# A change to a kernel

A Trainium2 kernel in Tile. Each change is traced through the code before it is run; then its result is given, and at the end why.

## The inputs

The reference program's inputs, by name, type and shape:

~~~text
x: float32 [64, 32, 256]
ctx_1024: float32 [64, 257, 256]
mask_BxS2_bk0: bool [64, 257]
L0_xattn_rms_scale: float32 [256]
L0_xattn_q_w: float32 [4, 256, 64]
L0_xattn_kv_w: float32 [2, 1, 256, 64]
L0_xattn_out_w: float32 [4, 64, 256]
L0_attn_Wq: float32 [256, 256]
L0_attn_Wk: float32 [256, 256]
L0_attn_Wv: float32 [256, 256]
L0_attn_Wo: float32 [256, 256]
L0_attn_qn_w: float32 [16]
L0_attn_kn_w: float32 [16]
L0_ffn_Wg: float32 [256, 8]
L0_ffn_W1: float32 [8, 256, 512]
L0_ffn_W2: float32 [8, 512, 256]
L1_xattn_Wq_c: float32 [256, 256]
L1_xattn_bq_c: float32 [256]
L1_xattn_Wk_s: float32 [256, 256]
L1_xattn_bk_s: float32 [256]
L1_xattn_Wv_s: float32 [256, 256]
L1_xattn_bv_s: float32 [256]
L1_xattn_Wq_s: float32 [256, 256]
L1_xattn_bq_s: float32 [256]
L1_xattn_Wk_c: float32 [256, 256]
L1_xattn_bk_c: float32 [256]
L1_xattn_Wv_c: float32 [256, 256]
L1_xattn_bv_c: float32 [256]
L1_xattn_Wg: float32 [256, 512]
L1_xattn_bg: float32 [256]
L1_attn_Q_w: float32 [16, 256, 64]
L1_attn_Q_b: float32 [16, 64]
L1_attn_K_w: float32 [16, 256, 64]
L1_attn_K_b: float32 [16, 64]
L1_attn_V_w: float32 [16, 256, 64]
L1_attn_V_b: float32 [16, 64]
L1_attn_O_w: float32 [16, 64, 256]
L1_attn_O_b: float32 [256]
L1_ffn_Wr: float32 [256, 8]
L1_ffn_br: float32 [8]
L1_ffn_W_up: float32 [4, 256, 682]
L1_ffn_b_up: float32 [4, 682]
L1_ffn_W_down: float32 [8, 682, 256]
L1_ffn_b_down: float32 [8, 256]
L2_xattn_tab_g: float32 [256]
L2_xattn_tab_b: float32 [256]
L2_xattn_vid_g: float32 [256]
L2_xattn_vid_b: float32 [256]
L2_xattn_Wq: float32 [256, 768]
L2_xattn_Wk: float32 [256, 768]
L2_xattn_Wv: float32 [256, 768]
L2_xattn_q_g: float32 [768]
L2_xattn_q_b: float32 [768]
L2_xattn_k_g: float32 [768]
L2_xattn_k_b: float32 [768]
L2_xattn_Wo: float32 [768, 256]
L2_xattn_bo: float32 [256]
L2_attn_norm_g: float32 [256]
L2_attn_norm_b: float32 [256]
L2_attn_Wq: float32 [256, 1024]
L2_attn_Wkv: float32 [256, 2048]
L2_attn_q_scale: float32 [64]
L2_attn_k_scale: float32 [64]
L2_attn_null_kv: float32 [16, 4, 64]
L2_attn_Wout: float32 [1024, 256]
L2_ffn_w1_w: float32 [1024, 256]
L2_ffn_w1_s: float32 [1024]
L2_ffn_w2_w: float32 [1024, 256]
L2_ffn_w2_s: float32 [1024]
L2_ffn_h1_w: float32 [1024, 1024]
L2_ffn_h1_s: float32 [1024]
L2_ffn_h2_w: float32 [1024, 1024]
L2_ffn_h2_s: float32 [1024]
L2_ffn_w3_w: float32 [256, 1024]
L2_ffn_w3_s: float32 [256]
L3_xattn_Wq: float32 [256, 256]
L3_xattn_bq: float32 [256]
L3_xattn_Wk: float32 [256, 256]
L3_xattn_bk: float32 [256]
L3_xattn_Wv: float32 [256, 256]
L3_xattn_bv: float32 [256]
L3_xattn_Wo: float32 [256, 256]
L3_xattn_bo: float32 [256]
L3_attn_Wq: float32 [1024, 256]
L3_attn_Wk: float32 [1024, 256]
L3_attn_Wv: float32 [1024, 256]
L3_attn_Wo: float32 [256, 1024]
L3_attn_bo: float32 [256]
L3_ffn_packed_weight: int32 [16384]
L3_ffn_weight_scale: float32 [1]
L3_ffn_bias: float32 [256]
~~~

## The kernel

This version passes the check below. Parts that the changes do not touch are left out, as marked.

~~~python
import math
from contextlib import ExitStack, contextmanager
import numpy as np
import concourse.bass as bass
import concourse.tile as tile
from concourse import mybir
from concourse.masks import make_identity
F32 = mybir.dt.float32
I32 = mybir.dt.int32
U8 = mybir.dt.uint8
U32 = mybir.dt.uint32
AF = mybir.ActivationFunctionType
# ... lines 13 to 15 left out
B, T, S, D = 64, 32, 257, 256
NT = B * T // 128
# ... lines 18 to 23 left out
LN_EPS = 1e-5
# ... lines 25 to 29 left out
SLOTS = 23
RSQRT_SEED = 0x5F3759DF
N_SLOTS = 7
# ... lines 33 to 132 left out
def _routing():
    k, n = np.arange(128)[:, None], np.arange(128)[None, :]
    before = (k < n).astype(np.float32)
    tiles = ((n > k) & ((n - k) % 8 == 0)).astype(np.float32)
# ... lines 137 to 139 left out
    slot = np.broadcast_to(np.arange(SLOTS, dtype=np.float32), (128, SLOTS))
# ... lines 141 to 143 left out
def _host(i):
# ... lines 145 to 149 left out
    lo, hi, _ = _interp()
# ... lines 151 to 233 left out
def skewed(bodies):
    waiting = [g if isinstance(g, tuple) else (k, g) for k, g in enumerate(bodies)]
    waiting.sort(key=lambda g: g[0])
    step = waiting[0][0]
    live = []
    while waiting or live:
        while waiting and waiting[0][0] == step:
            live.append(waiting.pop(0)[1])
        live = [g for g in live if next(g, "end") != "end"]
        step += 1
class Perceiver:
    def __init__(self, ctx, tc, a):
# ... lines 246 to 249 left out
        self.wpool = ctx.enter_context(tc.tile_pool(name="weights", bufs=N_SLOTS))
# ... lines 251 to 260 left out
        self.ctx_st = self.sb(self.const, [128, 2 * B, 6], "ctx_st")
        self.ctx_st_x = self.sb(self.const, [B, 1, 6], "ctx_st_x")
        self.k_wT = self.sb(self.const, [128, 6, D], "k_wT")
# ... lines 264 to 266 left out
        dram = ctx.enter_context(tc.tile_pool(name="rows_d", bufs=1, space=bass.MemoryType.DRAM))
# ... lines 268 to 274 left out
    def as_written(self, *engines):
        nc = self.nc
        block = nc.cur_bb
        first = block.bb.instructions[-1]
        yield
        assert nc.cur_bb is block
        traced = block.bb.instructions
        start = next(k for k in reversed(range(len(traced))) if traced[k] is first) + 1
        engines = [e.engine for e in engines]
        last = {}
        for ins in traced[start:]:
            if ins.engine not in engines:
                continue
            if ins.engine in last:
                self.tc.add_manual_dep(
                    ins,
                    last[ins.engine].name,
                    mybir.DependencyInfo(mybir.DependencyClass.NoSync, mybir.DependencyReason.DATA),
                    reason="as_written",
                )
            last[ins.engine] = ins
    def sb(self, pool, shape, tag, dtype=F32, bufs=None):
        self.n_tiles += 1
        return pool.tile(shape, dtype, tag=tag, name=f"{tag}_{self.n_tiles}", bufs=bufs)
    def weight(self, src, k=None):
# ... lines 300 to 309 left out
    def col(self, name, c=0, n=1):
        at = COL[name][0] + c
        return self.cols[:, at : at + n]
    def table(self, name):
        at, n = CON[name]
# ... lines 315 to 331 left out
        for _ in range(4):
# ... lines 333 to 337 left out
    def normalized(self, pool, src, tag, eps=LN_EPS, out=None):
        nc = self.nc
        p, n = src.shape
        st = self.sb(pool, [p, 6], "ln_st")
        nc.vector.bn_stats(st, src)
        mv = self.sb(pool, [p, 2], "ln_mv")
        nc.vector.bn_aggr(mv, st)
        r = self.rsqrt(pool, mv[:, 1:2], eps, "ln_r")
        if out is None:
            out = self.sb(pool, [p, n], tag)
        nc.vector.tensor_scalar(out, src, mv[:, 0:1], r, ALU.subtract, ALU.mult)
        return out
    def transposed(self, ps, src, tag, n=2):
# ... lines 351 to 354 left out
    def mm(self, out, pairs):
        last = len(pairs) - 1
        for j, (l, r) in enumerate(pairs):
            self.nc.tensor.matmul(out, lhsT=l, rhs=r, start=j == 0, stop=j == last)
# ... lines 359 to 361 left out
    def layer_input(self, pool, ps, i, tag):
        n = self.normalized(pool, self.x[:, i, :], "n")
        pt = self.transposed(ps, n, tag)
        nT = self.sb(pool, [128, 2, 128], "nT")
# ... lines 366 to 370 left out
        src = self.a["ctx"][b]
# ... lines 372 to 380 left out
    def softmax_257(self, pool, src, scale=1.0, mx=None):
# ... lines 382 to 396 left out
    def keys_first(self, pool, ps, e, tag="pt"):
# ... lines 398 to 420 left out
    def mean_square(self, pool, st, tag):
        nc = self.nc
        p, n, _ = st.shape
# ... lines 424 to 433 left out
    def l0_xattn(self):
# ... lines 435 to 437 left out
        with ExitStack() as st:
            one = st.enter_context(tc.tile_pool(name="l0x_1", bufs=1))
            dram = st.enter_context(tc.tile_pool(name="l0x_d", bufs=1, space=bass.MemoryType.DRAM))
# ... lines 441 to 468 left out
            s1 = self.sb(one, [128, 2], "s1")
# ... lines 470 to 541 left out
            def queries(i):
# ... lines 543 to 558 left out
                nT = self.sb(pool, [128, 2, 128], "nT")
# ... lines 560 to 575 left out
            def context(n):
# ... lines 577 to 583 left out
                for c in range(2):
                    m = 2 * n + c
                    py = self.sb(ps, [128, D + 1 + 64], "y", bufs=3)
# ... lines 587 to 627 left out
                py = self.sb(ps, [128, D], "m", bufs=2)
# ... lines 629 to 636 left out
    def l0_attn(self):
# ... lines 638 to 640 left out
        with ExitStack() as st:
# ... lines 642 to 662 left out
            def turned(i):
                pt = self.sb(ps, [128, 2, 128], "m")
                self.transposed_into(pt, t_n[i], 2)
                nT = self.sb(pool, [128, 2, 128], "nT")
                nc.scalar.copy(nT, pt)
                t_nT[i] = nT
            def projected(i):
                nT, v = t_nT[i], vs[i % 4]
# ... lines 671 to 692 left out
            def heads_first(i):
# ... lines 694 to 697 left out
                for hh in range(2):
                    nc.scalar.activation(
# ... lines 700 to 702 left out
                        scale=kw[:, hh : hh + 1],
# ... lines 704 to 747 left out
            def output(i):
                py = self.sb(ps, [128, D], "o")
                self.mm(py, [(t_o[i][:, k, :], wo[:, k, :]) for k in range(4)])
                nc.vector.tensor_tensor(self.x[:, i, :], self.x[:, i, :], py, ALU.add)
# ... lines 752 to 772 left out
    def heads_softmax(self, pool, src, bd, scale, plus=0.0):
# ... lines 774 to 782 left out
        nc.scalar.activation(e, e, AF.Exp, scale=scale)
# ... lines 784 to 791 left out
    def routing_tables(self, one):
# ... lines 793 to 796 left out
        before = self.sb(one, [128, 264], "rt_before", BF16)
# ... lines 798 to 804 left out
        return dict(
# ... lines 806 to 810 left out
            slot=t[:, 328 : 328 + SLOTS],
# ... lines 812 to 814 left out
    def probabilities(self, one, pool, ps, wr, br, rows):
        nc = self.nc
        pl = self.sb(ps, [128, NT, 8], "l", bufs=1)
        for i in range(NT):
            self.normalized(pool, self.x[:, i, :], "n", out=rows[:, i, 0:D])
            pt = self.transposed(ps, rows[:, i, 0:D], "m")
            nT = self.sb(pool, [128, 2, 128], "nT")
# ... lines 822 to 852 left out
                [(tab["before"], masks[:, j].rearrange("p i e -> p (i e)")), (t, tab["tiles"])],
# ... lines 854 to 858 left out
        at = self.sb(pool, [128, 8], "pl_at", I32)
# ... lines 860 to 880 left out
        above = self.sb(one, [128, 8], "pl_above")
# ... lines 882 to 892 left out
    def l0_ffn(self):
        nc, tc, a = self.nc, self.tc, self.a
        wg = self.weight(a["l0f_wg"], 2)
        with ExitStack() as st:
            one = st.enter_context(tc.tile_pool(name="l0f_1", bufs=1))
            dram = st.enter_context(tc.tile_pool(name="l0f_d", bufs=1, space=bass.MemoryType.DRAM))
# ... lines 899 to 909 left out
            with tc.tile_pool(name="l0r", bufs=3) as pool:
# ... lines 911 to 938 left out
            at = self.sb(one, [128, NT, 8], "at")
# ... lines 940 to 948 left out
            with tc.tile_pool(name="l2r", bufs=1) as rows:
# ... lines 950 to 952 left out
            nc.vector.tensor_tensor(past, bcast(end[0:1], 1, SLOTS), bcast(tab["slot"][0:1], 2, 8), ALU.is_le)
# ... lines 954 to 960 left out
            w1 = w[:, :, 0:1024].rearrange("p e (k f) -> p e k f", k=2)
            w2 = w[:, :, 1024:2048].rearrange("p e (k f) -> p e k f", k=4)
            for s in range(SLOTS):
# ... lines 964 to 967 left out
                xT = self.sb(pool, [128, 2, 128], "nT")
# ... lines 969 to 976 left out
                py = self.sb(ps, [128, D], "y")
# ... lines 978 to 989 left out
    def l1_xattn(self):
# ... lines 991 to 996 left out
        with ExitStack() as st:
# ... lines 998 to 1003 left out
            def product(dst, u, v):
                for o in range(2):
                    pp = self.sb(ps, [128, D], "m")
                    self.mm(pp, [(u[:, k, o * 128 : (o + 1) * 128], v[:, k, :]) for k in range(2)])
                    nc.vector.tensor_copy(dst[:, o, :], pp)
# ... lines 1009 to 1021 left out
            A = self.sb(one, [128, 2, D], "A")
# ... lines 1023 to 1026 left out
            Bm = self.sb(one, [128, 2, D], "B")
# ... lines 1028 to 1046 left out
            def body(i):
# ... lines 1048 to 1074 left out
                n, nT = self.layer_input(pool, ps, i, "m")
# ... lines 1076 to 1082 left out
                pb = self.sb(ps, [128, 1], "m")
# ... lines 1084 to 1102 left out
                for side in range(2):
                    for k in range(2):
                        for b in range(NB):
                            q = slice(b * T, (b + 1) * T)
                            at = slice(side * 128 + b * T, side * 128 + (b + 1) * T)
                            nc.tensor.matmul(
                                ps2[q, side, :], lhsT=qs[:, k, at], rhs=nT[:, k, q], start=k == 0, stop=k == 1
# ... lines 1110 to 1113 left out
                nc.vector.tensor_tensor(m2, m2, sh, ALU.subtract)
                e2 = self.sb(pool, [128, 2, T], "e2")
                nc.vector.tensor_tensor(e2, ps2, bcast(m2, 2, T), ALU.subtract)
                nc.scalar.activation(e2, e2, AF.Exp, scale=1.0 / 16)
# ... lines 1118 to 1122 left out
                nc.scalar.copy(eT, pe)
                s2 = self.sb(pool, [128, 2], "s2")
                nc.vector.tensor_reduce(s2, e2, AX.X, ALU.add)
                nc.vector.reciprocal(s2, s2)
                nc.vector.tensor_tensor(s2, s2, wtab, ALU.mult)
                p2 = self.sb(pool, [128, T], "p2")
                nc.vector.tensor_scalar(p2, e2[:, 0, :], s2[:, 0:1], None, ALU.mult)
                nc.vector.scalar_tensor_tensor(p2, e2[:, 1, :], s2[:, 1:2], p2, ALU.mult, ALU.add)
                bd = bds[i % 2]
                for b in range(NB):
                    q = slice(b * T, (b + 1) * T)
                    nc.vector.transpose(bd[q, b, :], p2[q])
                pu = self.sb(ps, [128, D], "m")
                for c in range(2):
                    for b in range(NB):
                        q = slice(b * T, (b + 1) * T)
# ... lines 1139 to 1147 left out
                nc.scalar.copy(wT, pw)
# ... lines 1149 to 1151 left out
                nc.scalar.copy(uT, puT)
                py = self.sb(ps, [128, 2, D], "m")
                for k in range(2):
                    nc.tensor.matmul(
                        py.rearrange("p a n -> p (a n)"),
# ... lines 1157 to 1161 left out
                for k in range(2):
                    nc.tensor.matmul(py[:, 1, :], lhsT=wT[:, k, :], rhs=VC[:, k, 1, :], start=False, stop=k == 1)
# ... lines 1164 to 1166 left out
                nc.vector.tensor_tensor(z, py[:, 1, :], bg, ALU.add)
                nc.scalar.activation(z, z, AF.Tanh, scale=0.5)
                c2s = self.sb(pool, [128, D], "c2s")
                nc.vector.tensor_tensor(c2s, py[:, 0, :], bvs, ALU.add)
                s2c = self.sb(pool, [128, D], "s2c")
                nc.vector.tensor_tensor(s2c, pz, bvc, ALU.add)
                nc.gpsimd.tensor_tensor(c2s, c2s, s2c, ALU.subtract)
# ... lines 1174 to 1178 left out
    def attn64(self, name, w, biases, rows, masked, plus):
# ... lines 1180 to 1182 left out
        G = 2
        with ExitStack() as st:
# ... lines 1185 to 1189 left out
            NG = NT // G
            nTs, qks, vs, pos = {}, {}, {}, {}
            def rows_of(g):
                return [self.normalized(pool, self.x[:, G * g + j, :], f"n{j}") for j in range(G)]
            def turned(g, ns):
                nT = self.sb(pool, [128, 2, G * 128], "nTg")
                for j in range(G):
                    pt = self.transposed(ps, ns[j], "m")
                    nc.scalar.copy(nT[:, :, j * 128 : (j + 1) * 128], pt)
                nTs[g] = nT
            def projected(g, k):
                wt = (wq, wk)[k]
                t = self.sb(pool, [128, 8, G * 128], "qk"[k])
                for c in range(8):
                    pp = self.sb(ps, [128, G * 128], "m")
                    self.mm(pp, [(wt[:, kk, c * 128 : (c + 1) * 128], nTs[g][:, kk, :]) for kk in range(2)])
                    if biases:
                        nc.scalar.activation(t[:, c, :], pp, AF.Identity, bias=self.col(biases[k], c))
                    else:
                        nc.scalar.copy(t[:, c, :], pp)
                qks[g, k] = t
            def value_rows(g, j):
                v = self.sb(pool, [128, 1024], "v", bufs=4)
                for hf in range(2):
                    pv = self.sb(ps, [128, 512], "m")
                    f = slice(hf * 512, (hf + 1) * 512)
                    self.mm(pv, [(nTs[g][:, k, j * 128 : (j + 1) * 128], wv[:, k, f]) for k in range(2)])
                    nc.scalar.copy(v[:, f], pv)
                vs[g, j] = v
            def scores(g, j):
                qT, kT = qks[g, 0], qks[g, 1]
                psc = self.sb(ps, [128, 2, 512], "s", bufs=1)
                for c in range(8):
                    for b in range(NB):
                        q = slice(b * T, (b + 1) * T)
                        at = slice(j * 128 + b * T, j * 128 + (b + 1) * T)
                        for hh in range(2):
                            r = slice(64 * hh, 64 * hh + 64)
# ... lines 1228 to 1240 left out
            def weighted(g, j):
                v, bd = vs[g, j], bds[j]
                po = self.sb(ps, [128, 8, 128], "o", bufs=1)
                for h in range(16):
                    r = slice(64 * (h % 2), 64 * (h % 2) + 64)
# ... lines 1246 to 1249 left out
                if biases:
                    nc.vector.tensor_tensor(oT, po, bcast(self.col(biases[2], 0, 8), 2, 128), ALU.add)
                else:
                    nc.scalar.copy(oT, po)
                pos[g, j] = oT
            def output(g, j):
                i, oT = G * g + j, pos[g, j]
                py = self.sb(ps, [128, D], "m")
                self.mm(py, [(oT[:, c, :], wo[:, c, :]) for c in range(8)])
                xi = self.x[:, i, :]
                nc.gpsimd.tensor_tensor(xi, xi, bo, ALU.add)
                nc.vector.tensor_tensor(xi, xi, py, ALU.add)
            turned(0, rows_of(0))
            projected(0, 0)
            ns = rows_of(1)
# ... lines 1265 to 1267 left out
            turned(1, ns)
            for g in range(NG):
                more = g + 1 < NG
                scores(g, 0)
                if more:
                    projected(g + 1, 0)
                scores(g, 1)
                if g + 2 < NG:
                    ns = rows_of(g + 2)
                if more:
                    projected(g + 1, 1)
                weighted(g, 0)
                if more:
                    value_rows(g + 1, 0)
                output(g, 0)
                weighted(g, 1)
                if more:
                    value_rows(g + 1, 1)
                if g + 2 < NG:
                    turned(g + 2, ns)
                output(g, 1)
# ... lines 1289 to 1292 left out
    def l1_ffn(self):
# ... lines 1294 to 1297 left out
        with ExitStack() as st:
            one = st.enter_context(tc.tile_pool(name="l1f_1", bufs=1))
            dram = st.enter_context(tc.tile_pool(name="l1f_d", bufs=1, space=bass.MemoryType.DRAM))
# ... lines 1301 to 1309 left out
            sums = self.sb(dram, [NT * 128, D], "sums")
            nc.scalar.dma_start(sums.rearrange("(i p) f -> p i f", p=128), self.x)
# ... lines 1312 to 1336 left out
            for e in range(8):
                if e % 2 == 0:
                    up = self.weight(a["l1f_up"][e // 2], 2)
                t = self.sb(self.wpool, [128, 2048], "w")
# ... lines 1341 to 1345 left out
                for hf in range(2):
# ... lines 1347 to 1351 left out
                    nc.scalar.copy(xT[:, :, hf * 128 : (hf + 1) * 128], pt)
                    gs.append(g)
                mT = self.sb(pool, [128, 6, 256], "mT", bufs=2)
                for c, m in FC:
                    ph = self.sb(ps, [128, 256], "h")
                    self.mm(ph[:m], [(up[:, k, c * 128 : c * 128 + m], xT[:, k, :]) for k in range(2)])
                    nc.scalar.activation(
                        mT[:m, c, :], ph[:m], AF.Silu, bias=self.col("L1_ffn_b_up", 6 * (e // 2) + c)[:m]
                    )
                for hf in range(2):
                    py = self.sb(ps, [128, D], "y")
                    self.mm(
                        py,
# ... lines 1365 to 1368 left out
                    nc.vector.tensor_scalar(y, py, gs[hf][:, D + e : D + e + 1], None, ALU.mult)
                    nc.gpsimd.indirect_dma_start(
                        sums,
# ... lines 1372 to 1376 left out
            for i in range(NT):
                nc.sync.dma_start(self.x[:, i, :], sums[i * 128 : (i + 1) * 128, :])
    def l2_keys_map(self, one, ps, wk):
        nc = self.nc
        g, bt = self.col("L2_xattn_tab_g", 0, 2), self.col("L2_xattn_tab_b", 0, 2)
# ... lines 1382 to 1384 left out
        for k in range(2):
            nc.vector.tensor_scalar(wk[:, k, :], wk[:, k, :], mean[:, k : k + 1], None, ALU.subtract)
        gb = self.sb(one, [128, 2], "k_gb")
        nc.vector.tensor_tensor(gb, g, bt, ALU.subtract)
        nc.vector.tensor_scalar(gb, gb, 1.0 / D, None, ALU.mult)
        wt = self.sb(one, [128, 2, 768], "k_w")
        for hf in range(2):
            f = slice(hf * 384, (hf + 1) * 384)
            pr = self.sb(ps, [128, 384], "m", bufs=2)
            self.mm(pr, [(gb[:, k : k + 1].to_broadcast([128, 128]), wk[:, k, f]) for k in range(2)])
            for k in range(2):
                nc.vector.scalar_tensor_tensor(
                    wt[:, k, f], wk[:, k, f], g[:, k : k + 1], pr, ALU.mult, ALU.subtract
                )
        yield
        wT = self.k_wT
        for c in range(6):
# ... lines 1402 to 1406 left out
            nc.scalar.copy(wT[:, c, :], pt)
        yield
        q = self.sb(one, [128, 2, D], "k_q")
        for k in range(2):
            pq = self.sb(ps, [128, D], "m", bufs=2)
            self.mm(pq, [(wT[:, c, k * 128 : (k + 1) * 128], wT[:, c, :]) for c in range(6)])
            nc.scalar.copy(q[:, k, :], pq)
# ... lines 1414 to 1423 left out
        nc.vector.tensor_scalar(mr, mr, tot, None, ALU.subtract)
        for k in range(2):
            nc.vector.scalar_tensor_tensor(
                qm[:, k, 0:D], q[:, k, :], mr[:, k : k + 1], pc, ALU.subtract, ALU.subtract
# ... lines 1428 to 1432 left out
    def l2_row_scales(self, one, st, qa, qb, tot, tag):
# ... lines 1434 to 1436 left out
        sb = lambda t: self.sb(one, [p, n], tag + t)
# ... lines 1438 to 1440 left out
        v.tensor_tensor(d, st[:, :, 1], st[:, :, 4], ALU.subtract)
# ... lines 1442 to 1453 left out
        ab = self.sb(one, [p, 2, n], tag + "ab")
        v.tensor_tensor(ab[:, 0, :], rk, rc, ALU.mult)
        v.tensor_tensor(d, ab[:, 0, :], m, ALU.mult)
        v.tensor_tensor(ab[:, 1, :], rk, d, ALU.subtract)
        return m, rc, ab
    def l2_rows(self, one, ps):
# ... lines 1460 to 1464 left out
        m_, rc_, ab = self.l2_row_scales(one, self.ctx_st, self.k_qa, self.k_qb, self.k_tot, "s_")
        nc.vector.tensor_copy(self.c_mean.rearrange("p b c -> p (b c)"), m_)
        nc.vector.tensor_copy(self.c_rc.rearrange("p b c -> p (b c)"), rc_)
        pa = self.sb(ps, [B, 2, 2, 128], "m")
        t = self.sb(one, [128, 2, 2, B], "r_abc")
        nc.vector.tensor_copy(t, ab.rearrange("p j (b c) -> p c j b", c=2))
        for j in range(2):
            for c in range(2):
                nc.tensor.transpose(pa[:, c, j, :], t[:, c, j, :], self.ident)
        abT = self.sb(one, [B, 2, 2, 128], "r_abT")
        nc.scalar.copy(abT, pa)
# ... lines 1476 to 1486 left out
        nc.vector.tensor_scalar(xr, xr, xm, xrc, ALU.subtract, ALU.mult)
# ... lines 1488 to 1491 left out
    def l2_xattn(self):
# ... lines 1493 to 1496 left out
        with ExitStack() as st:
            one = st.enter_context(tc.tile_pool(name="l2x_1", bufs=1))
            dram = st.enter_context(tc.tile_pool(name="l2x_d", bufs=1, space=bass.MemoryType.DRAM))
            abd, mean, rc, nxT, wT = self.abd, self.c_mean, self.c_rc, self.nxT, self.k_wT
# ... lines 1501 to 1505 left out
            for j, n in enumerate(("q_g", "q_b")):
                nc.vector.scalar_tensor_tensor(
                    qg[:, 6 * j : 6 * j + 6],
                    self.col("L2_xattn_" + n, 0, 6),
                    0.125,
                    self.col("L2_xattn_k_g", 0, 6),
# ... lines 1512 to 1517 left out
            with ExitStack() as st1:
# ... lines 1519 to 1533 left out
                pb = self.sb(ps, [128, 6], "m")
                for f in range(6):
                    self.mm(
                        pb[:, f : f + 1],
                        [
                            (wv[:, k, f * 128 : (f + 1) * 128], self.col("L2_xattn_tab_b", k))
# ... lines 1540 to 1542 left out
                nc.vector.tensor_copy(bvp, pb)
                for k in range(2):
                    nc.vector.tensor_scalar(
                        wv[:, k, :], wv[:, k, :], self.col("L2_xattn_tab_g", k), None, ALU.mult
# ... lines 1547 to 1551 left out
            t_n, t_q, t_u, t_o, t_c, t_s, t_p = ({} for _ in range(7))
            def row_values():
# ... lines 1554 to 1557 left out
                nc.scalar.copy(vx, pv)
                for hs in range(0, 12, 2):
                    t = self.sb(pool, [B, 2, D], "nv", bufs=1)
                    for h in range(hs, hs + 2):
                        r = slice(64 * (h % 2), 64 * (h % 2) + 64)
                        pn = self.sb(ps, [B, D], "m")
                        self.mm(pn, [(vx[r, h // 2, :], wo[r, h // 2, :])])
                        if h % 2:
                            nc.scalar.copy(t[:, h - hs, :], pn)
                        else:
                            nc.vector.tensor_copy(t[:, h - hs, :], pn)
                    nc.sync.dma_start(nvd[:, hs : hs + 2, :], t)
# ... lines 1570 to 1573 left out
            def scaled(out, src, mr):
                nc.vector.tensor_scalar(out, src, mr[0][:, 0:1], mr[1], ALU.subtract, ALU.mult)
# ... lines 1576 to 1589 left out
            def turned(i):
                pt = self.transposed(ps, t_n[i], "m")
                nT = self.sb(pool, [128, 2, 128], "nT")
                for k in range(2):
                    nc.scalar.activation(
                        nT[:, k, :],
                        pt[:, k, :],
                        AF.Identity,
                        bias=self.col("L2_xattn_vid_b", k),
                        scale=self.col("L2_xattn_vid_g", k),
                    )
                t_n[i] = nT
            def projected(i):
                pqs = []
                bs = self.sb(pool, [128, 2, 6], "w_bs")
                for hf in range(2):
                    pq = self.sb(ps, [128, 384], "m")
                    f = slice(hf * 384, (hf + 1) * 384)
                    self.mm(pq, [(t_n[i][:, k, :], wq[:, k, f]) for k in range(2)])
                    nc.vector.bn_stats(bs[:, hf, :], pq)
                    pqs.append(pq)
# ... lines 1611 to 1634 left out
            def heads_first(i):
                q = t_q[i][0]
                q2 = self.sb(pool, [128, 6, 128], "q2", bufs=1)
                for tr in range(2):
                    pqT = self.transposed(ps, q[:, tr * 384 : (tr + 1) * 384], "m", 3)
                    for ff in range(3):
                        f = 3 * tr + ff
                        nc.scalar.activation(
# ... lines 1643 to 1646 left out
                            scale=qg[:, f : f + 1],
                        )
                t_q[i] = q2
            def folded(i):
                q2 = t_q[i]
                ut = self.sb(pool, [128, 2, NB, 12, T], "ut")
                for tr in range(2):
                    for k in range(2):
                        pus = [self.sb(ps, [128, 3, 128], "m") for _ in range(2)]
                        for ff in range(3):
                            f = 3 * tr + ff
                            for hh in range(2):
                                r = slice(64 * hh, 64 * hh + 64)
# ... lines 1660 to 1663 left out
                        for hh in range(2):
                            dst = ut[:, k, :, 6 * tr + hh : 6 * tr + 6 : 2, :].rearrange("p b h t -> p h b t")
                            src = pus[hh].rearrange("p h (b t) -> p h b t", b=NB)
                            if hh:
                                nc.scalar.copy(dst, src)
                            else:
                                nc.vector.tensor_copy(dst, src)
# ... lines 1671 to 1693 left out
            def output(i):
                py = self.sb(ps, [128, D], "m")
                self.mm(
                    py, [(es[i % 2], nvs[i % 2])] + [(t_o[i][:, f, :], wo[:, f, :]) for f in range(6)]
                )
                xi = self.x[:, i, :]
                nc.gpsimd.tensor_tensor(xi, xi, bo, ALU.add)
                nc.vector.tensor_tensor(xi, xi, py, ALU.add)
            def loaded(b):
# ... lines 1703 to 1706 left out
                ab = self.sb(pool, [128, 2, S], "ab", bufs=3)
                nc.sync.dma_start(ab, abd[b : b + 1].to_broadcast([128, 2, S]))
                t_c[b] = ct, cT, ab
            def rows_scaled(b):
                ct, cT, ab = t_c[b]
                nc.gpsimd.tensor_tensor(cT, cT, bcast(ab[:, 0, :], 1, 2), ALU.mult)
                nc.gpsimd.tensor_tensor(cT, cT, bcast(ab[:, 1, :], 1, 2), ALU.add)
# ... lines 1714 to 1717 left out
            def scores(b):
# ... lines 1719 to 1723 left out
                for g in range(3):
# ... lines 1725 to 1733 left out
                    pss.append(psc)
                bi = self.sb(pool, [128, 3], "bi")
                nc.vector.tensor_tensor(bi, nm, zz[:, bl, :], ALU.subtract)
# ... lines 1737 to 1749 left out
            def rows_first(b):
# ... lines 1751 to 1754 left out
                for c in range(P2):
# ... lines 1756 to 1758 left out
                    if c:
                        nc.scalar.copy(pT[:, c], pp)
# ... lines 1761 to 1763 left out
                if bl == NB - 1:
# ... lines 1765 to 1767 left out
                    nc.scalar.copy(e, pe)
# ... lines 1769 to 1774 left out
            def sums(b):
                i, bl = b // NB, b % NB
                uo, cn, pT = t_u[i][1], t_c[b][1], t_p[b]
                for k in range(2):
# ... lines 1779 to 1788 left out
                    else:
                        nc.scalar.copy(uo[:, k, :, bl, :], pu)
            def tile_steps(n):
                return [
# ... lines 1793 to 1798 left out
                    (turned, n + 3),
# ... lines 1800 to 1802 left out
                    (output, n - 9),
                ]
            st.enter_context(self.as_written(nc.tensor, nc.vector, nc.scalar))
            for n in range(-6, B + 7):
                steps = [(loaded, n + 1), (scores, n - 2), (sums, n - 4)]
# ... lines 1808 to 1818 left out
    def l2_attn(self):
# ... lines 1820 to 1822 left out
        with ExitStack() as st:
# ... lines 1824 to 1828 left out
            nc.vector.tensor_scalar(qs, self.col("L2_attn_q_scale"), 8.0, None, ALU.mult)
            ks = self.col("L2_attn_k_scale")
# ... lines 1831 to 1851 left out
            for j in range(3):
                t = self.sb(one, [128, 8, NB, 2 + T], f"kT{j}")
                for b in range(NB):
                    for hh in range(2):
                        q = slice(64 * hh, 64 * hh + 64)
                        nc.vector.tensor_scalar(t[q, :, b, 0:2], pn[q, :, hh, :], ks[q], None, ALU.mult)
                kTs.append(t)
# ... lines 1859 to 1867 left out
            for c in range(8):
                for hh in range(2):
                    q = slice(64 * hh, 64 * hh + 64)
# ... lines 1871 to 1879 left out
            t_n, t_nT, t_qk, t_T, t_v, t_p, t_o = ({} for _ in range(7))
# ... lines 1881 to 1886 left out
            def scaled(src, mr, tag):
                mv, r = mr
                out = self.sb(pool, [128, D], tag)
                nc.vector.tensor_scalar(out, src, mv[:, 0:1], r, ALU.subtract, ALU.mult)
# ... lines 1891 to 1899 left out
            def turned(i):
                n, n2 = t_n[i]
                pt = self.transposed(ps, n, "m")
                nT = self.sb(pool, [128, 2, 128], "nT")
                nc.scalar.copy(nT, pt)
                pt = self.transposed(ps, n2, "m")
                n2T = self.sb(pool, [128, 2, 128], "n2T")
                for k in range(2):
                    nc.scalar.activation(
                        n2T[:, k, :],
                        pt[:, k, :],
                        AF.Identity,
                        bias=self.col("L2_attn_norm_b", k),
                        scale=self.col("L2_attn_norm_g", k),
                    )
                t_nT[i] = n2T, nT
            def projected(i, k):
# ... lines 1917 to 1919 left out
                for hf in range(2):
                    f = slice(hf * 512, (hf + 1) * 512)
# ... lines 1922 to 1933 left out
            def heads_first(i, k):
                pT = self.transposed_into(self.sb(ps, [128, 8, 128], "b"), t_qk[i, k], 8)
                if k:
                    t = kTs[i % 3]
                    nc.scalar.activation(
                        t[:, :, :, 2:K], pT.rearrange("p c (b t) -> p c b t", b=NB), AF.Copy, scale=ks
                    )
                else:
                    t = self.sb(pool, [128, 8, 128], "q")
                    nc.scalar.activation(t, pT, AF.Copy, scale=qs)
                t_T[i, k] = t
            def value_rows(i):
                v = self.sb(pool, [128, 1024], "v", bufs=3)
                for hf in range(2):
                    pv = self.sb(ps, [128, 512], "m")
                    f = slice(hf * 512, (hf + 1) * 512)
                    self.mm(pv, [(t_nT[i][1][:, k, :], wv[:, k, f]) for k in range(2)])
                    nc.scalar.copy(v[:, f], pv)
                t_v[i] = v
            def scores(i):
                qT, kT = t_T[i, 0], t_T[i, 1]
                psc = self.sb(ps, [128, 2, 512], "c", bufs=1)
                for c in range(8):
                    for b in range(NB):
                        q = slice(b * T, (b + 1) * T)
                        for hh in range(2):
                            r = slice(64 * hh, 64 * hh + 64)
# ... lines 1961 to 1970 left out
            def exponentials(i):
# ... lines 1972 to 1974 left out
                nc.vector.tensor_tensor(s, s, bcast(mx, 2, K), ALU.subtract)
# ... lines 1976 to 1986 left out
            def weighted(i):
# ... lines 1988 to 1991 left out
                nc.scalar.copy(p0T[:32], pp0)
                po = self.sb(ps, [128, 8, 128], "c", bufs=1)
                for h in range(16):
                    r = slice(64 * (h % 2), 64 * (h % 2) + 64)
# ... lines 1996 to 1999 left out
                nc.scalar.copy(oT, po)
                t_o[i] = oT, p0T
            def output(i):
                oT, p0T = t_o[i]
                py = self.sb(ps, [128, D], "m")
                self.mm(py, [(p0T, nvo)] + [(oT[:, c, :], wo[:, c, :]) for c in range(8)])
                nc.vector.tensor_tensor(self.x[:, i, :], self.x[:, i, :], py, ALU.add)
            norm_1(0), norm_2(0), norm_3(0), turned(0)
            st.enter_context(self.as_written(nc.tensor, nc.vector, nc.scalar, nc.gpsimd))
            for i in range(NT + 2):
                steps = [
                    (i - 2, diagonal),
                    (i, lambda t: projected(t, 0)),
                    (i + 1, norm_1),
                    (i, lambda t: lengths(t, 0)),
                    (i - 2, weighted),
                    (i + 1, norm_2),
                    (i, lambda t: projected(t, 1)),
                    (i, lambda t: unit(t, 0)),
                    (i + 1, norm_3),
                    (i - 1, scores),
                    (i, lambda t: lengths(t, 1)),
                    (i - 1, exponentials),
                    (i - 2, output),
                    (i, lambda t: unit(t, 1)),
                    (i - 1, divided),
                    (i, value_rows),
                    (i, lambda t: heads_first(t, 0)),
                    (i + 1, turned),
                    (i, lambda t: heads_first(t, 1)),
                ]
                for t, step in steps:
                    if 0 <= t < NT and not (t == 0 and step in (norm_1, norm_2, norm_3, turned)):
                        step(t)
    def transposed_into(self, out, src, n):
        for c in range(n):
            self.nc.tensor.transpose(out[:, c, :], src[:, c * 128 : (c + 1) * 128], self.ident)
# ... lines 2037 to 2042 stand in the diff
        with ExitStack() as st:
            one = st.enter_context(tc.tile_pool(name="l2f_1", bufs=1))
            h2 = []
            for q in range(4):
                t = self.sb(one, [128, 8, 256], f"h2_{q}")
                nc.sync.dma_start(t, a["l2f_h2"][q].rearrange("p (k n) -> p k n", k=8))
# ... lines 2049 to 2091 stand in the diff
        wo = self.weight(a["l3x_wo"], 4)
        with ExitStack() as st:
            one = st.enter_context(tc.tile_pool(name="l3x_1", bufs=1))
            dram = st.enter_context(tc.tile_pool(name="l3x_d", bufs=1, space=bass.MemoryType.DRAM))
            pool = st.enter_context(tc.tile_pool(name="l3x", bufs=3))
            ps = st.enter_context(tc.tile_pool(name="l3x_p", bufs=2, space=PSUM))
            bo = self.row(one, "L3_xattn_bo")
            bv = self.sb(one, [64, 4], "bv")
            nc.sync.dma_start(bv, a["l3x_bv"])
            oTs = self.zeroed(one, [128, 4, NB, T], "oT")
            half = self.sb(one, [128, 2], "half")
            nc.vector.tensor_scalar(half, self.table("pair"), 0.25, None, ALU.mult)
            xT = self.sb(one, [128, 2, B], "xT")
            nc.sync.dma_start(xT, a["ctxXT"].rearrange("p (k b) -> p k b", k=2))
            vd = self.sb(dram, [4, B, 4, 16], "vd")
            pv = self.sb(ps, [B, D], "m")
            self.mm(pv, [(xT[:, k, :], wv[:, k, :]) for k in range(2)])
            vx = self.sb(one, [B, D], "vx")
            nc.vector.tensor_copy(vx, pv)
            for j in range(4):
                nc.sync.dma_start(vd[j], vx.rearrange("b (r j d) -> j b r d", r=4, j=4)[j])
            tiles = {}
            def start(i):
                _, nT = self.layer_input(pool, ps, i, "m")
                pq = self.sb(ps, [128, 2, 128], "m")
                for o in range(2):
                    self.mm(pq[:, o, :], [(wq[:, k, o * 128 : (o + 1) * 128], nT[:, k, :]) for k in range(2)])
                q = self.sb(pool, [128, 2, 128], "q")
                for o in range(2):
                    nc.scalar.activation(q[:, o, :], pq[:, o, :], AF.Identity, bias=self.col("L3_xattn_bq", o))
                qb = self.sb(pool, [128, 2, NB, 2, T], "qb")
                for c in range(2):
                    nc.gpsimd.tensor_tensor(
                        qb[:, c],
# ... lines 2126 to 2137 left out
            def finish(i):
# ... lines 2139 to 2148 left out
                py = self.sb(ps, [128, D], "m")
                self.mm(py, [(oT[:, h].rearrange("p b t -> p (b t)"), wo[:, h, :]) for h in range(4)])
                xi = self.x[:, i, :]
                nc.gpsimd.tensor_tensor(xi, xi, bo, ALU.add)
                nc.vector.tensor_tensor(xi, xi, py, ALU.add)
            def body(b):
# ... lines 2155 to 2161 left out
                for o in range(2):
                    pk = self.sb(ps, [128, S], "m")
                    self.mm(pk, [(wk[:, k, o * 128 : (o + 1) * 128], cT[:, k, :]) for k in range(2)])
                    nc.scalar.activation(kT[:, o, :], pk, AF.Identity, bias=self.col("L3_xattn_bk", o))
# ... lines 2166 to 2172 left out
                pss = [self.sb(ps, [128, S], "s", bufs=4) for _ in range(4)]
                for c in range(2):
                    for r in range(4):
                        f = slice(32 * r, 32 * r + 32)
# ... lines 2177 to 2194 left out
                for c in range(2):
# ... lines 2196 to 2198 left out
                    if c:
                        nc.scalar.copy(eT[:, c], pe)
# ... lines 2201 to 2209 left out
                for j in range(4):
                    q = slice(j * T, (j + 1) * T)
# ... lines 2212 to 2218 left out
    def l3_ffn(self):
        nc, tc, a = self.nc, self.tc, self.a
        with ExitStack() as st:
# ... lines 2222 to 2230 left out
            for q in range(4):
                u = self.sb(pool, [128, 2, 64], "u", I32)
                nc.vector.tensor_scalar(u, pk, 2 * q, 3, ALU.logical_shift_right, ALU.bitwise_and)
                nc.vector.tensor_scalar(w[:, :, q, :], u, 1.0, ws, ALU.subtract, ALU.mult)
            w = w.rearrange("p k q r -> p k (q r)")
            for i in range(NT):
                n = self.normalized(pool, self.x[:, i, :], "n")
# ... lines 2238 to 2247 left out
                nc.vector.tensor_scalar(t, t, MAGIC, 127.0, ALU.subtract, ALU.min)
# ... lines 2249 to 2251 left out
                nc.scalar.copy(tT, pt)
                py = self.sb(ps, [128, D], "y")
                self.mm(py, [(tT[:, k, :], w[:, k, :]) for k in range(2)])
# ... lines 2255 to 2257 left out
                nc.vector.tensor_tensor(y, xi, py, ALU.add)
# ... lines 2259 to 2273 left out
def perceiver(tc, a):
    with ExitStack() as ctx:
        p = Perceiver(ctx, tc, a)
        with tc.tile_pool(name="forms", bufs=1) as pool:
# ... lines 2278 to 2296 left out
~~~

## The check

Each version is built for the chip and then run in the instruction-level simulator with its race detector on. The run must end, and the outputs must be finite and agree with the reference within bounds. A version can fail by a data race, a semaphore race, a deadlock, NaN or inf, wrong values, a read of memory that it has not written, or a refusal by the build. The simulator fills memory that was never written with NaN and refuses most reads of bytes that still belong to an earlier tile. Tile gives a tile its slot at its first write; tiles of one tag take their slots in the order in which the code first writes them, while other ready work may be reordered; a deadlock over slots is found when the kernel is built. The race detector takes semaphore waits and drains, with what follows from them, as order. Queue order serves between TensorE's matmuls and transposes, except in the row-tile case below; on another engine it does not order a compute instruction's write after an earlier compute instruction's read, whatever the distance. It also counts as data races, when nothing orders them, two engines on one PSUM bank and 32-partition quadrant, reads included; two matmuls from different row tiles of one tiling mode into one bank and quadrant; and two Pool instructions in which different Q7 cores both read or both write the same 16 partitions, the cores being counted from each operand's start partition. A wait on an engine's compute instruction covers its earlier compute instructions. Most reads of SBUF or PSUM bytes last written under another tensor's name are refused, padding included.

## Change 1, to the kernel above

~~~diff
--- before.py
+++ after.py
@@ -2037,6 +2037,7 @@
         return out
     def l2_ffn(self):
         nc, tc, a = self.nc, self.tc, self.a
+        NG, TG = 8, 256
         w1 = self.weight(a["l2f_w1"], 2)
         w2 = self.weight(a["l2f_w2"], 2)
         h1 = [self.weight(a["l2f_h1"][q], 8) for q in range(4)]
@@ -2049,43 +2050,125 @@
                 h2.append(t)
             w3 = self.sb(one, [128, 8, 256], "w3")
             nc.sync.dma_start(w3, a["l2f_w3"].rearrange("p (k n) -> p k n", k=8))
-            hs = (h1, h2)
             pool = st.enter_context(tc.tile_pool(name="l2f", bufs=2))
             ps = st.enter_context(tc.tile_pool(name="l2f_p", bufs=2, space=PSUM))
             s3 = self.row(one, "L2_ffn_w3_s")
-            for g in range(4):
-                nT = self.sb(pool, [128, 2, 512], "nTg")
-                for j in range(4):
-                    n = self.normalized(pool, self.x[:, 4 * g + j, :], "n")
+            slot = self.sb(self.wpool, [128, 2048], "w").rearrange("p (j k n) -> p j k n", j=2, k=4)
+            spare = [slot[:, 0], slot[:, 1], self.k_wT[:, 0:4, :]]
+            u_st = self.ctx_st.rearrange("p b s -> p (b s)")
+            us = [
+                [self.sb(one, [128, 2, 128], f"u{j}") for j in range(3)],
+                [u_st[:, 256 * j : 256 * j + 256].rearrange("p (m t) -> p m t", m=2) for j in range(3)],
+            ]
+            def combined(w, name, engines):
+                out = []
+                for q, eng in enumerate(engines):
+                    top, low = w[q], w[2 + q]
+                    a11, a12, a21, a22 = top[:, 0:4], top[:, 4:8], low[:, 0:4], low[:, 4:8]
+                    s1, s2, s4 = (spare.pop() if spare else self.sb(one, [128, 4, 256], f"{name}_{q}{j}") for j in range(3))
+                    eng.tensor_tensor(s1, a21, a22, ALU.add)
+                    eng.tensor_tensor(s2, s1, a11, ALU.subtract)
+                    eng.tensor_tensor(a21, a11, a21, ALU.subtract)
+                    eng.tensor_tensor(s4, a12, s2, ALU.subtract)
+                    out.append((a11, a12, s4, a22, s1, s2, a21))
+                return out
+            hA, hB, hC, nTs, ns = {}, {}, {}, {}, {}
+            def normed(g):
+                ns[g] = []
+                for i in range(TG // 128 * g, TG // 128 * (g + 1)):
+                    ns[g].append(self.normalized(pool, self.x[:, i, :], "n"))
+            def turned(g):
+                nT = self.sb(pool, [128, 2, TG], "nTg", bufs=1)
+                for j, n in enumerate(ns[g]):
                     pt = self.transposed(ps, n, "m")
                     nc.scalar.copy(nT[:, :, j * 128 : (j + 1) * 128], pt)
-                h = self.sb(pool, [128, 8, 512], "h")
+                nTs[g] = nT
+            def halves(h, tag):
+                b11, b12 = h[:, 0:4, 0:128], h[:, 0:4, 128:256]
+                b21, b22 = h[:, 4:8, 0:128], h[:, 4:8, 128:256]
+                t1, t2, t4 = (self.sb(pool, [128, 4, 128], f"{tag}{j}", bufs=1) for j in range(3))
+                nc.gpsimd.tensor_tensor(t1, b12, b11, ALU.subtract)
+                nc.gpsimd.tensor_tensor(t2, b22, t1, ALU.subtract)
+                nc.gpsimd.tensor_tensor(b12, b22, b12, ALU.subtract)
+                nc.gpsimd.tensor_tensor(t4, b21, t2, ALU.subtract)
+                return b11, b21, b22, t4, t1, t2, b12
+            def gated(g):
+                h = self.sb(pool, [128, 8, TG], "hA", bufs=1)
                 for c in range(8):
                     o = slice(c * 128, (c + 1) * 128)
-                    pa = self.sb(ps, [128, 512], "h")
-                    self.mm(pa, [(w1[:, k, o], nT[:, k, :]) for k in range(2)])
-                    pb = self.sb(ps, [128, 512], "h2")
-                    self.mm(pb, [(w2[:, k, o], nT[:, k, :]) for k in range(2)])
-                    t = self.sb(pool, [128, 512], "t")
+                    pab = self.sb(ps, [128, 2, TG], "ab")
+                    pa, pb = pab[:, 0], pab[:, 1]
+                    self.mm(pa, [(w1[:, k, o], nTs[g][:, k, :]) for k in range(2)])
+                    self.mm(pb, [(w2[:, k, o], nTs[g][:, k, :]) for k in range(2)])
+                    t = self.sb(pool, [128, TG], "t", bufs=1)
                     nc.scalar.activation(t, pa, AF.Silu, scale=self.col("L2_ffn_w1_s", c))
                     nc.vector.scalar_tensor_tensor(
                         h[:, c, :], pb, self.col("L2_ffn_w2_s", c), t, ALU.mult, ALU.mult
                     )
-                for w, name in zip(hs, ("L2_ffn_h1_s", "L2_ffn_h2_s")):
-                    h2 = self.sb(pool, [128, 8, 512], "h")
-                    for c in range(8):
-                        o = slice((c % 2) * 128, (c % 2) * 128 + 128)
-                        pa = self.sb(ps, [128, 512], "h")
-                        self.mm(pa, [(w[c // 2][:, k, o], h[:, k, :]) for k in range(8)])
-                        nc.scalar.activation(h2[:, c, :], pa, AF.Gelu, scale=self.col(name, c))
-                    h = h2
-                for j in range(4):
-                    i = 4 * g + j
+                hA[g] = halves(h, "tA")
+            def hidden(A, B, name, tag):
+                out = self.sb(pool, [128, 8, TG], tag, bufs=1)
+                for q in range(2):
+                    def product(n):
+                        dst = self.sb(ps, [128, 2, 128], "p", bufs=4)
+                        for m in range(2):
+                            self.mm(
+                                dst[:, m, :],
+                                [(A[q][n][:, k, m * 128 : (m + 1) * 128], B[n][:, k, :]) for k in range(4)],
+                            )
+                        return dst
+                    def done(src, sums, low, right):
+                        nc.vector.tensor_tensor(src, src, sums, ALU.add)
+                        for m in range(2):
+                            c = 4 * low + 2 * q + m
+                            nc.scalar.activation(
+                                out[:, c, 128 * right : 128 * right + 128],
+                                src[:, m, :],
+                                AF.Gelu,
+                                scale=self.col(name, c),
+                            )
+                    u1, u2, u3 = us[q]
+                    p1 = product(0)
+                    nc.scalar.copy(u1, p1)
+                    p6 = product(5)
+                    nc.vector.tensor_tensor(u2, u1, p6, ALU.add)
+                    done(product(1), u1, 0, 0)
+                    p7 = product(6)
+                    nc.vector.tensor_tensor(u3, u2, p7, ALU.add)
+                    p5 = product(4)
+                    nc.vector.tensor_tensor(u2, u2, p5, ALU.add)
+                    done(p5, u3, 1, 1)
+                    done(product(2), u2, 0, 1)
+                    done(product(3), u3, 1, 0)
+                return out
+            def output(g):
+                h = hC[g]
+                for j in range(TG // 128):
+                    i = TG // 128 * g + j
                     py = self.sb(ps, [128, D], "m")
                     self.mm(py, [(h[:, k, j * 128 : (j + 1) * 128], w3[:, k, :]) for k in range(8)])
-                    y = self.sb(pool, [128, D], "y")
-                    nc.vector.tensor_tensor(y, py, s3, ALU.mult)
-                    nc.gpsimd.tensor_tensor(self.x[:, i, :], self.x[:, i, :], y, ALU.add)
+                    nc.vector.tensor_tensor(py, py, s3, ALU.mult)
+                    nc.vector.tensor_tensor(self.x[:, i, :], self.x[:, i, :], py, ALU.add)
+            st.enter_context(self.as_written(nc.tensor, nc.vector, nc.scalar))
+            normed(0)
+            turned(0)
+            for g in range(-1, NG + 1):
+                if g + 2 < NG:
+                    normed(g + 2)
+                if 0 <= g - 1:
+                    hC[g - 1] = hidden(A2, hB[g - 1], "L2_ffn_h2_s", "hC")
+                if 0 <= g < NG:
+                    hB[g] = halves(hidden(A1, hA[g], "L2_ffn_h1_s", "hB"), "tB")
+                if g + 1 < NG:
+                    gated(g + 1)
+                if g + 2 < NG:
+                    turned(g + 2)
+                if g == -1:
+                    A1 = combined(h1, "h1s", (nc.vector, nc.gpsimd))
+                if g == 0:
+                    A2 = combined(h2, "h2s", (nc.gpsimd, nc.gpsimd))
+                if 0 <= g - 1:
+                    output(g - 1)
     def l3_xattn(self):
         nc, tc, a = self.nc, self.tc, self.a
         wq, wk, wv = (self.weight(a["l3x_w"][j], 2) for j in range(3))
~~~

### Trace

1. Diff in order.
 - `NG, TG = 8, 256`: eight groups of 256 tokens.
 - `hs` goes. `slot`, a seventh `wpool` "w" tile, is added.
 - `spare` holds three [128,4,256] views, one of them in `k_wT`. `us[0]` is three new 1 KiB tiles; `us[1]` is three views of `ctx_st`.
 - `combined` rewrites the `h1`/`h2` weights partly in place and adds `h1s`/`h2s` tiles.
 - `normed`, `turned`, `halves`, `gated`, `hidden` and `output` replace the loop. Pool tags are "nTg", "n", "hA", "tA0-2", "t", "hB", "tB0-2", "hC", plus small statistics. PSUM tags are "m", "ab", "p".
 - The residual add moves from Pool to Vector, through PSUM.
 - `as_written` now covers tensor, vector and scalar. The main loop is `range(-1, NG + 1)`.

2. Views. `ctx_st` is [128,128,6], 768 floats; the slices 0:256, 256:512 and 512:768 fill it exactly. `slot` is 2*4*256 = 2048. `k_wT[:, 0:4, :]` is [128,4,256]. `spare.pop()` gives q=0 of `h1s` s1=k_wT, s2=slot[1], s4=slot[0]; the other nine are new tiles. Every view is written by `combined` or by the u lines before a read, and under its own tile name. Earlier uses of `k_wT` and `ctx_st` are accesses that Tile orders against these writes. Closed.

3. Is the algebra right? `combined` gives S1=A21+A22, S2=S1-A11, S3=A11-A21 (in a21, after s1 has read it), S4=A12-S2. `halves` gives T1=B12-B11, T2=B22-T1, T3=B22-B12 (in b12, after t1 has read it), T4=B21-T2. Index pairs: 0 A11·B11, 1 A12·B21, 2 S4·B22, 3 A22·T4, 4 S1·T1, 5 S2·T2, 6 S3·T3. Then u1=P1, u2=P1+P6, u3=u2+P7, and u2 becomes u2+P5. C11=P2+u1 at (low 0, right 0); C22=P5+u3 at (1,1); C12=P3+u2 at (0,1); C21=A22·T4+u3 at (1,0). With T4=B21-T2 the plus sign on C21 is right. This is the Winograd form.

4. Do block names match the layout? The old code used `w[c // 2]` at column (c%2)*128. `top = w[q]` makes chunks 2q and 2q+1, `low = w[2 + q]` makes 4+2q and 5+2q, and `c = 4 * low + 2 * q + m` agrees: q=1, low=1, m=1 gives 7. The k halves are 0:4 and 4:8 on both sides; token halves 0:128 and 128:256. The scale column uses c. fp32 differences add only small rounding error. Closed.

5. PSUM space: "m" 2, "ab" 2 (2*256*4 = 2048 bytes, one bank each), "p" 4 (1 KiB padded to a bank). That is eight banks, exactly full.

6. Accumulation in shared banks. In `gated`, `mm(pa)` ends before `mm(pb)` starts; the second start clears written-bits of the bank, not data, as the Trainium skill's PSUM page says, and pa is never accumulated again. The same holds for m=0 then m=1 in `product`. Closed.

7. Bank conflicts. The Silu read of `pa` is traced after the `pb` matmuls in one tile, so Tile's bank tracking makes it wait for both. The Vector read of `pb` needs `t`, so it follows Silu. In `done`, Vector writes `src` and both Gelu reads follow. `p5` is read by Vector into u2, then overwritten by Vector; Tile tracks that pair as a dependence. `tensor_tensor(src, src, sums)` has one PSUM input, and writes fp32 to PSUM, which is legal by the PSUM page. In `output`, `py` in place with SBUF `s3`, then x plus `py`, is legal too. Pool touches only SBUF, with operands starting at partition 0, so each core stays in its own 16 partitions.

8. Slots, trips by hand. Before the loop: normed(0), turned(0). g=-1: normed(1), gated(0) reads nT0, turned(1) reuses "nTg" after it, then A1. g=0: normed(2), hB[0] from hA[0], gated(1) reuses hA after those matmuls, turned(2), A2. g=1: normed(3), hC[0] reads hB[0], then hB[1] reuses its slot, gated(2), turned(3), output(0). g=2: hC[1] follows output(0). g=7: hC[6], hB[7], output(6). g=8: hC[7], output(7). Tags with bufs=1 are each reused only after the previous tile's last reader in program order; "n" keeps two tiles, both read by `turned` before the next `normed`.

9. Can the pinned order deadlock? `as_written` chains each of three engines in traced order, and every slot reuse in step 8 waits on an earlier traced instruction. Within `hidden`, "p" has four slots: p1, p6, P2 and p7 are consumed before later products need their slots. `product(4)` takes p1's slot after the u1 copy. Pool's order stays free, but its inputs and slots come from earlier lines. No cycle. A1 is set at g=-1 and read from g=0; A2 is set at g=0 and read from g=1.

10. `wpool`: w1, w2 and four h1 make six; `slot` is the seventh of `N_SLOTS = 7`. Its first write waits only for a layer-2 attention weight to be released. Later `l3_xattn` weights follow these tiles' last reads. Closed.

11. SBUF. `wpool` 7*8 = 56 KiB. `one`: h2 32, w3 8, s3 about 1, nine new tiles 36, u 3: 80. `pool`: nTg 2, n 2, hA 8, tA 6, t 1, hB 8, tB 6, hC 8: 41 plus small statistics. Sum 177 KiB. Constants shown: `k_wT` 6, `ctx_st` 3, x 16 (16 tiles of 256 floats), giving about 202 of the roughly 208 KiB the SBUF page allows. The rest (identity, columns, tables, row statistics) is declared in lines left out, so the exact total cannot be formed. Visible ones are small. The reuse of `k_wT`, `ctx_st` and the spare weight slot saves 17 KiB. This stays an open but unproved risk.

12. Weighing. The arithmetic, slots, banks and ordering all close. The riskiest new access is the in-place `tensor_tensor(src, src, sums, ALU.add)` on a PSUM tile, closed by its single PSUM input, its fp32 output and tracked order with the Gelu reads. The remaining doubt is a build refusal for space. The forecast is a pass.

Verdict before the run: it passes the check (chance of passing: 77 in 100).

### Result

The version passed the check. It also gave the right result on a Trainium2 chip.

## Why change 1 passed

A near version deadlocked:

~~~text
DeadlockException: Deadlock detected!
Tile nTg_6853_24912 (needed by I-24926, InstTensorCopy from kernel.py::2082) is waiting for a slot of tag 'nTg' of pool 'l2f' (bufs=1); all of that tag's slots are held by nTg_6840_24883.
Tile ab_6871_24958 (needed by I-24959, InstMatmult from kernel.py::358) is waiting for a slot of tag 'ab' of pool 'l2f_p' (bufs=2); all of that tag's slots are held by ab_6867_24942, ab_6869_24950.
If the tiles on a line above must be live at the same time, raise bufs= for their tag or give some of them another tag.
  line 2381, in kernel: with tile.TileContext(nc) as tc:
~~~

From that version to this one (the hunks that bear on the fault; 4 others are left out):

~~~diff
--- before.py
+++ after.py
@@ -2075,8 +2074,11 @@
                 return out
             hA, hB, hC, nTs, ns = {}, {}, {}, {}, {}
+            def normed(g):
+                ns[g] = []
+                for i in range(TG // 128 * g, TG // 128 * (g + 1)):
+                    ns[g].append(self.normalized(pool, self.x[:, i, :], "n"))
             def turned(g):
                 nT = self.sb(pool, [128, 2, TG], "nTg", bufs=1)
-                for j in range(TG // 128):
-                    n = self.normalized(pool, self.x[:, TG // 128 * g + j, :], "n", out=self.sb(pool, [128, D], "n", bufs=1))
+                for j, n in enumerate(ns[g]):
                     pt = self.transposed(ps, n, "m")
                     nc.scalar.copy(nT[:, :, j * 128 : (j + 1) * 128], pt)
@@ -2158,10 +2151,10 @@
                     nc.vector.tensor_tensor(self.x[:, i, :], self.x[:, i, :], py, ALU.add)
             st.enter_context(self.as_written(nc.tensor, nc.vector, nc.scalar))
+            normed(0)
             turned(0)
-            A1 = A2 = None
             for g in range(-1, NG + 1):
                 if g + 2 < NG:
-                    turned(g + 2) if g >= 0 else turned(1)
-                if 0 <= g - 1 < NG:
+                    normed(g + 2)
+                if 0 <= g - 1:
                     hC[g - 1] = hidden(A2, hB[g - 1], "L2_ffn_h2_s", "hC")
                 if 0 <= g < NG:
@@ -2169,9 +2162,11 @@
                 if g + 1 < NG:
                     gated(g + 1)
+                if g + 2 < NG:
+                    turned(g + 2)
                 if g == -1:
-                    A1 = combined(h1, "h1s", nc.vector)
+                    A1 = combined(h1, "h1s", (nc.vector, nc.gpsimd))
                 if g == 0:
-                    A2 = combined(h2, "h2s", nc.gpsimd)
-                if 0 <= g - 1 < NG:
+                    A2 = combined(h2, "h2s", (nc.gpsimd, nc.gpsimd))
+                if 0 <= g - 1:
                     output(g - 1)
     def l3_xattn(self):
~~~

The fragile place is the single "nTg" buffer under `as_written(nc.tensor, nc.vector, nc.scalar)`. Here `gated(g + 1)` is traced before `turned(g + 2)`, so every reader of the held nT comes before the copy that needs its slot. `normed(g + 2)` still runs early, but it takes only "n" and statistics tiles.

The near version called `turned(1)` at g=-1, ahead of `gated(0)`. The message shows nTg_6853 (I-24926, a tensor copy, matching `nc.scalar.copy(nT[...], pt)`) waiting for nTg_6840. Likely these are nT1 and nT0. `as_written` pins that copy ahead of `gated(0)`'s Silu on ScalarE. With the copy stuck no Silu runs, so the two "ab" slots (ab_6867, ab_6869) stay held. The third chunk's ab_6871 cannot start (I-24959), and it and the chunks after it are the readers that nT0 must wait for. That closes the cycle.

The deciding rule comes from the check's text, the code and the message: with bufs=1 a slot returns only after its tile's last reader, and a pinned engine cannot run that reader's consumers first. The deadlock was found at build, so nothing reached a chip; this version ran right on one.

The trace in hindsight. The forecast was right. Step 8 decided it: "gated(0) reads nT0, turned(1) reuses "nTg" after it", with step 9 adding the pinned order. Step 12 named the in-place PSUM add as riskiest, while the near run broke on "nTg", which step 8 had closed.

Step 11 is false in "saves 17 KiB": `k_wT[:, 0:4, :]` gives 4, `slot` 8 and `ctx_st` 3, which makes 15. Its sums 80, 41, 177 and 202 recount. The result settles its open space doubt. Step 10's "waits only for a layer-2 attention weight" rested on left-out lines.

To carry over. When a software-pipelined loop fills a bufs=1 tile under a pinned engine order, check that each refill is traced after the last reader of the tile it replaces, and that this reader's own PSUM slots are not freed by work pinned behind the refill.
